# A change to a kernel

A Trainium2 kernel in Tile for eight cores. Each change is traced through the code before it is run; then its result is given, and at the end why.

## The inputs

From the reference program:

~~~python
kernel_name = 'mk_prb_d1_jaxref_r4_a5697a'
_drawn_inputs = setup_float32
def setup_float32(seed: int=0):
    np.random.seed(seed)
    _w = jnp.asarray
    def _L0_attn_setup():
        import jax, jax.numpy as jnp
        import numpy as np
        DIM = 256
        B, N = (8, 1024)
        EPS = 1e-06
        key = jax.random.key(0)
        k1, k2, k3, k4 = jax.random.split(key, 4)
        x = jax.random.normal(k1, (B, N, DIM), dtype=jnp.float32)
        s = 1.0 / np.sqrt(DIM)
        W_qkv = jax.random.uniform(k2, (3 * DIM, DIM), jnp.float32, -s, s)
        W_out = jax.random.uniform(k3, (DIM, DIM), jnp.float32, -s, s)
        b_out = jax.random.uniform(k4, (DIM,), jnp.float32, -s, s)
        return {'x': x, 'W_qkv': W_qkv, 'W_out': W_out, 'b_out': b_out}
    _L0_attn_in = _L0_attn_setup()
    def _L0_ffn_setup():
        import jax, jax.numpy as jnp
        import numpy as np
        B, T, C = (2, 128, 256)
        I = 1024
        E = 8
        K = 2
        key = jax.random.key(0)
        ks = jax.random.split(key, 8)
        s = 0.02
        return {'x': jax.random.normal(ks[0], (B, T, C), jnp.float32), 'Wr1': jax.random.normal(ks[1], (C, C // 4), jnp.float32) * s, 'br1': jnp.zeros((C // 4,), jnp.float32), 'Wr2': jax.random.normal(ks[2], (C // 4, E), jnp.float32) * s, 'br2': jnp.zeros((E,), jnp.float32), 'Ws1': jax.random.normal(ks[3], (C, I), jnp.float32) * s, 'bs1': jnp.zeros((I,), jnp.float32), 'Ws2': jax.random.normal(ks[4], (I, C), jnp.float32) * s, 'bs2': jnp.zeros((C,), jnp.float32), 'We1': jax.random.normal(ks[5], (E, C, I), jnp.float32) * s, 'be1': jnp.zeros((E, I), jnp.float32), 'We2': jax.random.normal(ks[6], (E, I, C), jnp.float32) * s, 'be2': jnp.zeros((E, C), jnp.float32)}
    _L0_ffn_in = _L0_ffn_setup()
    _d = {'L0_attn_x': _L0_attn_in['x'], 'L0_attn_W_qkv': _L0_attn_in['W_qkv'], 'L0_attn_W_out': _L0_attn_in['W_out'], 'L0_attn_b_out': _L0_attn_in['b_out'], 'L0_ffn_Wr1': _L0_ffn_in['Wr1'], 'L0_ffn_br1': _L0_ffn_in['br1'], 'L0_ffn_Wr2': _L0_ffn_in['Wr2'], 'L0_ffn_br2': _L0_ffn_in['br2'], 'L0_ffn_Ws1': _L0_ffn_in['Ws1'], 'L0_ffn_bs1': _L0_ffn_in['bs1'], 'L0_ffn_Ws2': _L0_ffn_in['Ws2'], 'L0_ffn_bs2': _L0_ffn_in['bs2'], 'L0_ffn_We1': _L0_ffn_in['We1'], 'L0_ffn_be1': _L0_ffn_in['be1'], 'L0_ffn_We2': _L0_ffn_in['We2'], 'L0_ffn_be2': _L0_ffn_in['be2']}
    _x0 = _d['L0_attn_x']
    _d['L0_attn_x'] = jax.random.normal(jax.random.fold_in(jax.random.key(0), 1), (8, 512, 256), dtype=_x0.dtype)
    del _x0
    return _d
def setup_float32(seed=0):
    import zlib
    import numpy as np
    out = dict(_drawn_inputs(seed))
    spreads = {'L0_ffn_br1': (0.0, 0.1),
     'L0_ffn_br2': (0.0, 0.1),
     'L0_ffn_bs1': (0.0, 0.1),
     'L0_ffn_bs2': (0.0, 0.1),
     'L0_ffn_be1': (0.0, 0.35),
     'L0_ffn_be2': (0.0, 0.1)}
    factors = {'L0_attn_W_qkv': 3.697, 'L0_attn_W_out': 3.624}
    for name, (base, spread) in spreads.items():
        noise = np.random.default_rng([zlib.crc32(name.encode()), seed]).standard_normal(out[name].shape)
        drawn = base * np.exp(spread * noise) if base else spread * noise
        out[name] = jnp.asarray(drawn.astype(out[name].dtype))
    for name, factor in factors.items():
        out[name] = (out[name] * factor).astype(out[name].dtype)
    return out
def setup_inputs():
    return {k: jnp.asarray(v).astype(jnp.bfloat16) for k, v in setup_float32(0).items()}
~~~

## The kernel

This version passes the check below.

~~~python
import concourse.bass as bass
from concourse import mybir
from concourse.libnrt import CoreAddress, get_dma_mask_from_physical, logical_to_physical_core_id
from concourse.masks import make_identity, make_upper_triangular
BF = mybir.dt.bfloat16
F32 = mybir.dt.float32
I32 = mybir.dt.int32
ALU = mybir.AluOpType
ACTF = mybir.ActivationFunctionType
AX = mybir.AxisListType
ET = mybir.EngineType
GROUPS = [list(range(8))]
E = 8
C2, POOL0, TS, NT = 118, 128, 32, 8
PLACES = (1, 2, 2, 1, 1, 1)
STARTS = [TS * sum(PLACES[:i]) for i in range(len(PLACES))]
SLOTS = POOL0 + TS * NT
MID = SLOTS // 2
FAR = 9000.0
def input_shard_spec():
    return {"L0_attn_x": (("core_a", "core_b", "hbm"), None, None)}
def kernel(tc, ins, outs):
    nc = tc.nc
    x = ins["L0_attn_x"]
    out = outs[0]
    mm = nc.tensor.matmul
    tr = nc.tensor.transpose
    V = nc.vector
    with (
        tc.manual_schedule(engines={ET.PE, ET.Activation, ET.DVE, ET.Pool}),
        tc.sbuf_pool(name="const", bufs=1) as cp,
        tc.sbuf_pool(name="work", bufs=4) as wp,
        tc.psum_pool(name="ph", bufs=3) as ph,
        tc.psum_pool(name="pa", bufs=1) as pa,
        tc.psum_pool(name="py", bufs=2) as py,
    ):
        xs = cp.tile([128, 4, 256], BF, name="xs")
        xv = x[0].rearrange("(t p) c -> p t c", p=128)
        nc.sync.dma_start(xs[:, 0, :], xv[:, 0, :])
        nc.scalar.dma_start(xs[:, 1, :], xv[:, 1, :])
        nc.sync.dma_start(xs[:, 2:4, :], xv[:, 2:4, :])
        wr1 = cp.tile([128, 2, 64], BF, name="wr1")
        nc.sync.dma_start(wr1[:], ins["L0_ffn_Wr1"].rearrange("(k p) j -> p k j", p=128))
        ws1 = cp.tile([128, 2, 1024], BF, name="ws1")
        nc.sync.dma_start(ws1[:], ins["L0_ffn_Ws1"].rearrange("(k p) i -> p k i", p=128))
        br1 = cp.tile([64, 1], BF, name="br1")
        nc.sync.dma_start(br1[:], ins["L0_ffn_br1"][:].unsqueeze(1))
        wr2 = cp.tile([65, 8], BF, name="wr2")
        nc.sync.dma_start(wr2[0:64, :], ins["L0_ffn_Wr2"][:, :])
        nc.sync.dma_start(wr2[64:65, :], ins["L0_ffn_br2"][:].unsqueeze(0))
        bs1 = cp.tile([128, 8], BF, name="bs1")
        nc.sync.dma_start(bs1[:], ins["L0_ffn_bs1"].rearrange("(p b) -> p b", b=8))
        wv = cp.tile([128, 2, 256], BF, name="wv")
        nc.sync.dma_start(wv[:], ins["L0_attn_W_qkv"][512:768, :].rearrange("(t p) c -> p t c", p=128))
        woT = cp.tile([128, 2, 256], BF, name="woT")
        nc.sync.dma_start_transpose(woT[:], ins["L0_attn_W_out"][:, :])
        ws2 = cp.tile([128, 8, 256], BF, name="ws2")
        nc.sync.dma_start(ws2[:], ins["L0_ffn_Ws2"].rearrange("(p b) c -> p b c", b=8))
        wqT = cp.tile([128, 2, 512], BF, name="wqT")
        nc.sync.dma_start_transpose(wqT[:], ins["L0_attn_W_qkv"][0:512, :])
        be1 = cp.tile([128, 8, 8], BF, name="be1")
        nc.sync.dma_start(be1[:], ins["L0_ffn_be1"].rearrange("e (p b) -> p e b", b=8))
        nc.scalar.preload_act_table(ACTF.Sqrt)
        warm = cp.tile([128, 512], BF, name="warm")
        V.memset(warm[:], 0.0)
        ident = cp.tile([128, 128], BF, name="ident")
        make_identity(nc, ident[:])
        utri = cp.tile([128, 128], BF, name="utri")
        make_upper_triangular(nc, utri[:], val=1.0, diag=False)
        iota8 = cp.tile([128, 8], F32, name="iota8")
        nc.gpsimd.iota(iota8[:], pattern=[[1, 8]], base=0, channel_multiplier=0, allow_small_or_imprecise_dtypes=True)
        riota = cp.tile([128, 8], F32, name="riota")
        nc.gpsimd.iota(riota[:], pattern=[[-1, 8]], base=7, channel_multiplier=0, allow_small_or_imprecise_dtypes=True)
        iota = cp.tile([128, SLOTS], BF, name="iota")
        nc.gpsimd.iota(iota[:], pattern=[[1, SLOTS]], base=1 - MID, channel_multiplier=0, allow_small_or_imprecise_dtypes=True)
        eps = cp.tile([128, 1], F32, name="eps")
        V.memset(eps[:], 1e-5)
        onesq = cp.tile([128, 128], BF, name="onesq")
        V.memset(onesq[:], 1.0)
        r1T = cp.tile([65, 512], BF, name="r1T")
        dsel = cp.tile([128, 4, SLOTS], BF, name="dsel")
        dgat = cp.tile([128, 4, SLOTS], BF, name="dgat")
        h2 = cp.tile([128, 8, 128], BF, name="h2")
        bsel = cp.tile([10, 128], BF, name="bsel")
        subv = cp.tile([128, 8], F32, name="subv")
        flov = cp.tile([128, 8], F32, name="flov")
        basev = cp.tile([128, 8], F32, name="basev")
        posv = cp.tile([128, 8], F32, name="posv")
        starts = cp.tile([128, 6], F32, name="starts")
        sizes = cp.tile([128, 6], F32, name="sizes")
        for c, (tile_, vals) in enumerate((
            (subv, [1e6, 1e6, float(C2), 0, 0, 0, 0, 0]),
            (flov, [0, 0, 0.5, 0, 0, 0, 0, 0]),
            (basev, [FAR + 1000.0, FAR + 1000.0, 0] + [float(C2)] * 5),
            (posv, [0] * 8),
            (starts, [float(v) for v in STARTS]),
            (sizes, [float(TS * v) for v in PLACES]),
        )):
            nc.gpsimd.memset(tile_[:], vals[-1])
            for i, v in enumerate(vals):
                if v != vals[-1]:
                    nc.gpsimd.memset(tile_[:, i : i + 1], v)
        b2 = cp.tile([10, 256], BF, name="b2")
        wvo = cp.tile([128, 2, 256], BF, name="wvo")
        xT = cp.tile([128, 2, 512], BF, name="xT")
        wup = py.tile([128, 2, 512], F32, name="wup", tag="y")
        for i in range(8):
            mm(wup[:, i % 2, :], warm[:, 0:128], warm[:], start=True, stop=True)
        xn = cp.tile([128, 4, 256], BF, name="xn")
        st = cp.tile([128, 4, 6], F32, name="st")
        mv = cp.tile([128, 4, 2], F32, name="mv")
        rstd = cp.tile([128, 4], F32, name="rstd")
        def stats(t):
            V.bn_stats(st[:, t, :], xs[:, t, :])
        def aggr(h):
            for t in (2 * h, 2 * h + 1):
                V.bn_aggr(mv[:, t, :], st[:, t, :])
            hv = slice(2 * h, 2 * h + 2)
            nc.scalar.activation(rstd[:, hv], mv[:, hv, 1], ACTF.Sqrt, bias=eps[:])
        def norm(h):
            hv = slice(2 * h, 2 * h + 2)
            V.reciprocal(rstd[:, hv], rstd[:, hv])
            for t in (2 * h, 2 * h + 1):
                V.tensor_scalar(xn[:, t, :], xs[:, t, :], mv[:, t, 0:1], rstd[:, t : t + 1], ALU.subtract, ALU.mult)
        def x_T(j, a, b):
            for t in range(a, b):
                for k in range(2):
                    tr(xtp[j][:, k, (t - a) * 128 : (t - a + 1) * 128], xn[:, t, k * 128 : (k + 1) * 128], ident[:])
        xtp = [ph.tile([128, 2, 128], BF, name=f"xtp{j}", tag="h") for j in range(2)]
        xtp.append(py.tile([128, 2, 256], BF, name="xtp2", tag="y"))
        stats(0)
        stats(1)
        aggr(0)
        stats(2)
        norm(0)
        x_T(0, 0, 1)
        nc.scalar.copy(xT[:, :, 0:128], xtp[0][:])
        x_T(1, 1, 2)
        stats(3)
        aggr(1)
        nc.scalar.preload_act_table(ACTF.Silu)
        V.tensor_copy(xT[:, :, 128:256], xtp[1][:])
        norm(1)
        nc.gpsimd.memset(r1T[64:65, :], 1.0)
        perm = cp.tile([1, 9], I32, name="perm")
        nc.gpsimd.memset(perm[:], 0)
        nc.gpsimd.dma_start(b2[0:8, :], ins["L0_ffn_be2"][:, :])
        nc.gpsimd.dma_start(b2[8:9, :], ins["L0_ffn_bs2"][:].unsqueeze(0))
        nc.gpsimd.dma_start(b2[9:10, :], ins["L0_attn_b_out"][:].unsqueeze(0))
        class Dense:
            def __init__(self, wa, wb, bias, last=True, rank=None):
                self.bias, self.last, self.hts, self.hps, self.yp = bias, last, {}, {}, None
                if rank is None:
                    self.w1 = lambda k, i: wa[:, k, i::8]
                    self.w2 = lambda i: wb[:, i, :]
                else:
                    self.w1 = lambda k, i: wa[:, bass.ds(rank, 1), k, i::8].squeeze(1)
                    self.w2 = lambda i: wb[:, bass.ds(rank, 1), i, :].squeeze(1)
            def fc1(self, i):
                hp = ph.tile([128, 512], F32, name="hp", tag="h")
                for k in range(2):
                    mm(hp[:], self.w1(k, i), xT[:, k, :], start=k == 0, stop=k == 1)
                self.act(i, hp[:])
            def fc1_part(self, i, a, b, hp=None):
                if a == 0:
                    self.hps[i] = ph.tile([128, 512], F32, name="hp", tag="h")[:] if hp is None else hp
                for k in range(2):
                    mm(self.hps[i][:, a:b], self.w1(k, i), xT[:, k, a:b], start=(a == 0 and k == 0), stop=k == 1, skip_group_check=True)
            def act(self, i, hp):
                h = wp.tile([128, 512], BF, name="h")
                nc.scalar.activation(h[:], hp, ACTF.Silu, bias=self.bias(i))
                self.hts[i] = h
            def fc2(self, i):
                if self.yp is None:
                    self.yp = py.tile([128, 4, 256], F32, name="yp", tag="y")
                for t in range(4):
                    mm(self.yp[:, t, :], self.hts[i][:, t * 128 : (t + 1) * 128], self.w2(i),
                       start=(i == 0 and t % 2 == 0), stop=(i == 7 and self.last), skip_group_check=True)
            def steps(self):
                out = []
                for i in range(10):
                    if i < 8:
                        out.append(lambda i=i: self.fc1(i))
                    if i >= 2:
                        out.append(lambda i=i: self.fc2(i - 2))
                return out
        acc = cp.tile([128, 4, 256], F32, name="acc")
        ob = cp.tile([128, 4, 256], BF, name="ob")
        sh = Dense(ws1, ws2, lambda i: bs1[:, i : i + 1])
        S = [lambda f=f, i=i: f(i) for f, i in (
            (sh.fc1, 4), (sh.fc1, 5), (sh.fc2, 0), (sh.fc2, 1), (sh.fc1, 6), (sh.fc2, 2), (sh.fc1, 7), (sh.fc2, 3),
            (sh.fc2, 4), (sh.fc2, 5), (sh.fc2, 6), (sh.fc2, 7))]
        pr = ph.tile([64, 512], F32, name="pr", tag="h")
        def router(a, b):
            for k in range(2):
                mm(pr[:, a:b], wr1[:, k, :], xT[:, k, a:b], start=(a == 0 and k == 0), stop=k == 1, skip_group_check=True)
        early = py.tile([128, 2, 512], F32, name="early", tag="y")
        def parts(blocks, a, b):
            for i in blocks:
                sh.fc1_part(i, a, b, early[:, i % 2, :] if i > 1 else None)
        router(0, 128)
        parts(range(4), 0, 128)
        router(128, 256)
        parts(range(2), 128, 256)
        x_T(2, 2, 4)
        parts(range(2, 4), 128, 256)
        V.tensor_copy(xT[:, :, 256:512], xtp[2][:])
        pw = pa.tile([128, 2, 256], F32, name="pw", tag="pl")
        for m in range(2):
            for k in range(2):
                mm(pw[:, m, :], wv[:, k, m * 128 : (m + 1) * 128], woT[:, k, :], start=k == 0, stop=k == 1)
        router(256, 512)
        V.memset(bsel[:], 0.0)
        V.tensor_copy(bsel[:, C2:POOL0], ident[0:10, 0:10])
        V.memset(h2[:, :, C2:POOL0], 0.0)
        V.tensor_scalar(r1T[0:64, :], pr[:], br1[:], 0.0, ALU.add, ALU.max)
        V.tensor_copy(wvo[:], pw[:])
        parts(range(4), 256, 512)
        for i in range(4):
            sh.act(i, sh.hps[i])
        pl = ph.tile([128, 4, 8], F32, name="pl", tag="h")
        for t in range(4):
            mm(pl[:, t, :], r1T[:, t * 128 : (t + 1) * 128], wr2[:], start=True, stop=True)
        lg = cp.tile([128, 4, 8], F32, name="lg")
        V.tensor_copy(lg[:], pl[:])
        mx = cp.tile([128, 4, 8], F32, name="mx")
        mi = cp.tile([128, 4, 8], mybir.dt.uint32, name="mi")
        for t in range(4):
            V.max(mx[:, t, :], lg[:, t, :])
        for t in range(4):
            V.max_index(mi[:, t, :], mx[:, t, :], lg[:, t, :])
        sm = cp.tile([128, 4, 8], F32, name="sm")
        V.tensor_tensor(sm[:], mx[:], mx[:, :, 0:1].to_broadcast([128, 4, 8]), ALU.subtract)
        mif = cp.tile([128, 4, 2], F32, name="mif")
        V.tensor_copy(mif[:], mi[:, :, 0:2])
        th = cp.tile([128, 4, 8], F32, name="th")
        nc.scalar.activation(th[:], sm[:], ACTF.Tanh, scale=0.5)
        sel = cp.tile([128, 2, 4, 8], F32, name="sel")
        iota8b = iota8[:].unsqueeze(1).to_broadcast([128, 4, 8])
        for j in range(2):
            V.tensor_tensor(sel[:, j], iota8b, mif[:, :, j : j + 1].to_broadcast([128, 4, 8]), ALU.is_equal)
        mb = cp.tile([128, 4, 8], BF, name="mb")
        V.tensor_tensor(mb[:], sel[:, 0], sel[:, 1], ALU.add)
        dn = cp.tile([128, 4, 8], F32, name="dn")
        V.tensor_scalar(dn[:], th[:], -1.0, 1.0, ALU.mult, ALU.add)
        V.reciprocal(dn[:], dn[:])
        for j in range(4):
            S[j]()
        pp = pa.tile([128, 5, 8], F32, name="pp", tag="pl")
        mm(pp[:, 0:4, :], utri[:], mb[:], start=True, stop=False, skip_group_check=True)
        for t in range(4):
            mm(pp[:, t + 1 : 5, :], onesq[:], mb[:, t : t + 1, :].to_broadcast([128, 4 - t, 8]), start=False, stop=t == 3, skip_group_check=True)
        S[4]()
        S[5]()
        S[6]()
        cnt = cp.tile([128, 5, 8], F32, name="cnt")
        V.tensor_copy(cnt[:], pp[:])
        ex = cp.tile([128, 4, 8], F32, name="ex")
        V.scalar_tensor_tensor(ex[:], th[:], 1.0, dn[:], ALU.add, ALU.mult)
        key = cp.tile([128, 8], F32, name="key")
        V.scalar_tensor_tensor(key[:], cnt[:, 4, :], 8.0, riota[:], ALU.mult, ALU.add)
        sme = cp.tile([128, 4], F32, name="sme")
        V.tensor_reduce(sme[:], ex[:], AX.X, ALU.add)
        cmp_ = cp.tile([128, 8, 8], F32, name="cmp_")
        V.tensor_tensor(cmp_[:], key[:].unsqueeze(1).to_broadcast([128, 8, 8]), key[:].unsqueeze(2).to_broadcast([128, 8, 8]), ALU.is_gt)
        V.reciprocal(sme[:], sme[:])
        rank = cp.tile([128, 8], F32, name="rank")
        V.tensor_reduce(rank[:], cmp_[:], AX.X, ALU.add)
        gd = cp.tile([128, 4], F32, name="gd")
        V.tensor_tensor(gd[:], ex[:, :, 0], ex[:, :, 1], ALU.subtract)
        R = cp.tile([128, 8, 8], F32, name="R")
        V.tensor_tensor(R[:], rank[:].unsqueeze(1).to_broadcast([128, 8, 8]), iota8[:].unsqueeze(2).to_broadcast([128, 8, 8]), ALU.is_equal)
        V.tensor_tensor(gd[:], gd[:], sme[:], ALU.mult)
        pe_ = cp.tile([1, 8, 8], F32, name="pe_")
        V.tensor_tensor(pe_[:], R[0:1], iota8[0:1].unsqueeze(1).to_broadcast([1, 8, 8]), ALU.mult)
        S[7]()
        S[8]()
        tp = cp.tile([128, 4], F32, name="tp")
        nc.scalar.activation(tp[:], gd[:], ACTF.Tanh, scale=0.25)
        nR = cp.tile([128, 8, 8], F32, name="nR")
        V.tensor_tensor(nR[:], R[:], cnt[:, 4, :].unsqueeze(1).to_broadcast([128, 8, 8]), ALU.mult)
        with nc.allow_low_precision(reason="small integers"):
            V.tensor_reduce(perm[:, 0:8], pe_[:], AX.X, ALU.add)
        _, er = nc.values_load_multi_w_load_instructions(
            perm[:, 0:3], engines=(ET.SP,), min_val=0, max_val=7,
            skip_runtime_bounds_check_because="a permutation of 0..7 built from compares")
        w1 = [cp.tile([128, 2, 1024], BF, name=f"w1_{r}") for r in range(9)]
        w2 = [cp.tile([128, 8, 256], BF, name=f"w2_{r}") for r in range(9)]
        def load(j, e, parts=(1, 2)):
            if 1 in parts:
                nc.sync.dma_start(w1[j][:], ins["L0_ffn_We1"][bass.ds(e, 1), :, :].rearrange("o (k p) i -> p (o k) i", p=128))
            if 2 in parts:
                nc.sync.dma_start(w2[j][:], ins["L0_ffn_We2"][bass.ds(e, 1), :, :].rearrange("o (p b) c -> p (o b) c", b=8))
        for r in (0, 2, 1):
            load(r, er[r])
        b1x = cp.tile([128, 8, 8, 8], F32, name="b1x")
        for r in range(E):
            nc.gpsimd.tensor_tensor(b1x[:, r], be1[:].rearrange("p e b -> p b e"), R[:, r, :].unsqueeze(1).to_broadcast([128, 8, 8]), ALU.mult)
        b1R = cp.tile([128, 8, 8], F32, name="b1R")
        nS = cp.tile([128, 8], F32, name="nS")
        V.tensor_reduce(nS[:], nR[:], AX.X, ALU.add)
        S[9]()
        exc = cp.tile([128, 8], F32, name="exc")
        V.tensor_tensor(exc[:], nS[:], subv[:], ALU.subtract)
        p12 = cp.tile([128, 2, 4], F32, name="p12")
        V.tensor_tensor(exc[:], exc[:], flov[:], ALU.max)
        V.tensor_scalar(p12[:, 0], tp[:], 0.5, 0.5, ALU.mult, ALU.add)
        V.tensor_scalar(p12[:, 1], tp[:], -0.5, 0.5, ALU.mult, ALU.add)
        dpos = cp.tile([128, 5, 6], F32, name="dpos")
        V.tensor_tensor(dpos[:], starts[:].unsqueeze(1).to_broadcast([128, 5, 6]), exc[:, 2:7].unsqueeze(2).to_broadcast([128, 5, 6]), ALU.subtract)
        step = cp.tile([128, 5, 6], F32, name="step")
        def place(r):
            V.scalar_tensor_tensor(step[:, r - 2], dpos[:, r - 2], posv[:, r : r + 1], sizes[:], ALU.is_lt, ALU.mult,
                                   accum_out=posv[:, r + 1 : r + 2])
        wj = cp.tile([128, 2, 4, 8], F32, name="wj")
        w = cp.tile([128, 4, 8], F32, name="w")
        place(2)
        for j in range(2):
            V.tensor_tensor(wj[:, j], sel[:, j], p12[:, j].unsqueeze(2).to_broadcast([128, 4, 8]), ALU.mult)
        place(3)
        V.tensor_tensor(w[:], wj[:, 0], wj[:, 1], ALU.add)
        place(4)
        S[10]()
        S[11]()
        sc = cp.tile([128, 2, 4], F32, name="sc")
        qT = cp.tile([128, 2, 512], BF, name="qT")
        kk = cp.tile([128, 4, 256], BF, name="kk")
        for h in range(2):
            pq = ph.tile([128, 2, 256], F32, name="pq", tag="h")
            for t in range(2):
                for k in range(2):
                    mm(pq[:, t, :], xT[:, k, (2 * h + t) * 128 : (2 * h + t + 1) * 128], wqT[:, k, 256:512], start=k == 0, stop=k == 1)
            V.tensor_scalar(kk[:, 2 * h : 2 * h + 2, :], pq[:], 0.0, 1e-6, ALU.max, ALU.add)
        for m in range(2):
            pq = ph.tile([128, 512], F32, name="pq", tag="h")
            for k in range(2):
                mm(pq[:], wqT[:, k, m * 128 : (m + 1) * 128], xT[:, k, :], start=k == 0, stop=k == 1)
            V.tensor_scalar(qT[:, m, :], pq[:], 0.0, 1e-6, ALU.max, ALU.add)
        V.tensor_reduce(b1R[:], b1x[:], AX.X, ALU.add)
        xk = cp.tile([128, 2, 256], BF, name="xk")
        pk = ph.tile([128, 2, 256], F32, name="pk", tag="h")
        for m in range(2):
            for t in range(4):
                mm(pk[:, m, :], xn[:, t, m * 128 : (m + 1) * 128], kk[:, t, :], start=t == 0, stop=t == 3)
        nc.scalar.copy(xk[:], pk[:])
        ks = cp.tile([128, 2], BF, name="ks")
        pks = pa.tile([128, 2], F32, name="pks", tag="pl")
        for m in range(2):
            for t in range(4):
                mm(pks[:, m : m + 1], kk[:, t, m * 128 : (m + 1) * 128], onesq[:, 0:1], start=t == 0, stop=t == 3)
        V.tensor_copy(ks[:], pks[:])
        def shared(t):
            V.tensor_tensor(acc[:, t, :], sh.yp[:, t, :], xs[:, t, :], ALU.add)
        offb = cp.tile([128, 8], F32, name="offb")
        tt = cp.tile([1, 5, 5], F32, name="tt")
        y8 = cp.tile([128, 8, 8], F32, name="y8")
        rt = cp.tile([1, 5], F32, name="rt")
        offE = cp.tile([128, 8], F32, name="offE")
        oh = cp.tile([1, 5, 6], F32, name="oh")
        sE = cp.tile([128, 4, 8], F32, name="sE")
        sx = cp.tile([128, 2, 32], F32, name="sx")
        pexp = cp.tile([1, 5], I32, name="pexp")
        s0 = cp.tile([128, 8], F32, name="s0")
        bump = cp.tile([128, 8], F32, name="bump")
        ovr = cp.tile([1, 8], F32, name="ovr")
        some = cp.tile([1, 8], F32, name="some")
        place(5)
        shared(0)
        place(6)
        V.tensor_scalar(some[:], exc[0:1, :], 0.0, None, ALU.is_gt)
        V.tensor_tensor(tt[:], posv[0:1, 3:8].unsqueeze(1).to_broadcast([1, 5, 5]), starts[0:1, 1:6].unsqueeze(2).to_broadcast([1, 5, 5]), ALU.is_le)
        V.tensor_tensor(offb[:], posv[:], basev[:], ALU.add)
        V.tensor_reduce(rt[:], tt[:], AX.X, ALU.add)
        V.tensor_tensor(y8[:], R[:].rearrange("p r e -> p e r"), offb[:].unsqueeze(1).to_broadcast([128, 8, 8]), ALU.mult)
        V.tensor_tensor(oh[:], rt[:].unsqueeze(2).to_broadcast([1, 5, 6]), iota8[0:1, 0:6].unsqueeze(1).to_broadcast([1, 5, 6]), ALU.is_equal)
        V.tensor_reduce(offE[:], y8[:], AX.X, ALU.add)
        V.tensor_tensor(oh[:], oh[:], perm[:, 2:8].unsqueeze(1).to_broadcast([1, 5, 6]), ALU.mult)
        shared(1)
        with nc.allow_low_precision(reason="small integers"):
            V.tensor_reduce(pexp[:], oh[:], AX.X, ALU.add)
        V.tensor_tensor(sE[:], cnt[:, 0:4, :], offE[:].unsqueeze(1).to_broadcast([128, 4, 8]), ALU.add)
        shared(2)
        V.tensor_tensor(sx[:], sel[:].rearrange("p j t e -> p j (t e)"),
                        sE[:].rearrange("p t e -> p (t e)").unsqueeze(1).to_broadcast([128, 2, 32]), ALU.mult)
        shared(3)
        _, et = nc.values_load_multi_w_load_instructions(
            pexp[:], engines=(ET.SP,), min_val=0, max_val=7, skip_runtime_bounds_check_because="an expert, from compares")
        b1s = cp.tile([128, NT // 4, 1024], BF, name="b1s")
        owner = [j for j, n in enumerate(PLACES) for _ in range(n)]
        for j in range(len(PLACES)):
            e = er[2] if j == 0 else et[j - 1]
            for n in range(NT):
                if owner[n] == j:
                    nc.sync.dma_start(b1s[TS * (n % 4) : TS * (n % 4 + 1), n // 4, :],
                                      ins["L0_ffn_be1"][bass.ds(e, 1), :].to_broadcast([TS, 1024]))
            if j:
                load(2 + j, e, (1,))
        for j in range(1, len(PLACES)):
            load(2 + j, et[j - 1], (2,))
        dj = cp.tile([128, 2, 4, SLOTS], BF, name="dj")
        def dispatch():
            for t in range(4):
                for j in range(2):
                    V.tensor_scalar(dj[:, j, t, :], iota[:], sc[:, j, t : t + 1], p12[:, j, t : t + 1], ALU.is_equal, ALU.mult)
            V.tensor_tensor(dgat[:], dj[:, 0], dj[:, 1], ALU.add)
            V.tensor_scalar(dsel[:], dgat[:], 0.0, None, ALU.is_gt)
            V.tensor_copy(dgat[:, :, C2 : C2 + 8], w[:])
            V.memset(dgat[:, :, C2 + 8 : POOL0], 1.0)
        wov = cp.tile([128, 4, 6], F32, name="wov")
        def overflow_flag():
            lim = cp.tile([1, 2, 8], F32, name="lim")
            V.tensor_tensor(lim[:, 0], riota[0:1, :], ovr[:], ALU.mult)
            V.scalar_tensor_tensor(lim[:, 1], iota8[0:1, :], -1.0, ovr[:], ALU.add, ALU.mult)
            flag = cp.tile([1, 2], I32, name="flag")
            with nc.allow_low_precision(reason="small integers"):
                V.tensor_reduce(flag[:], lim[:], AX.X, ALU.max)
            V.tensor_scalar(flag[:, 0:1], flag[:, 0:1], -1, 5, ALU.mult, ALU.add)
            return flag
        def overflow_gates():
            gov = cp.tile([128, 2, 4], F32, name="gov")
            V.tensor_scalar(gov[:], sc[:], SLOTS - MID + 0.5, None, ALU.is_gt)
            V.scalar_tensor_tensor(gov[:], sc[:], FAR + 900.0 - MID, gov[:], ALU.is_lt, ALU.mult)
            V.tensor_tensor(gov[:], gov[:], p12[:], ALU.mult)
            for j in range(2):
                V.tensor_tensor(wj[:, j], sel[:, j], gov[:, j].unsqueeze(2).to_broadcast([128, 4, 8]), ALU.mult)
            wo_ = cp.tile([128, 4, 8], F32, name="wo_")
            V.tensor_tensor(wo_[:], wj[:, 0], wj[:, 1], ALU.add)
            wox = cp.tile([128, 4, 6, 8], F32, name="wox")
            for t in range(4):
                V.tensor_tensor(wox[:, t], R[:, 2:8, :], wo_[:, t, :].unsqueeze(1).to_broadcast([128, 6, 8]), ALU.mult)
            V.tensor_reduce(wov[:].rearrange("p t r -> p (t r)"), wox[:].rearrange("p t r e -> p (t r) e"), AX.X, ALU.add)
        D0 = Dense(w1[0], w2[0], lambda i: b1R[:, 0, i : i + 1])
        S = D0.steps()
        S[0]()
        S[1]()
        mo = cp.tile([128, 2, 256], BF, name="mo")
        pk = ph.tile([128, 2, 256], F32, name="pk", tag="h")
        for m in range(2):
            for k in range(2):
                mm(pk[:, m, :], xk[:, k, m * 128 : (m + 1) * 128], wvo[:, k, :], start=k == 0, stop=k == 1)
        nc.scalar.copy(mo[:], pk[:])
        pd = pa.tile([128, 4], F32, name="pd", tag="pl")
        for t in range(4):
            for k in range(2):
                mm(pd[:, t : t + 1], qT[:, k, t * 128 : (t + 1) * 128], ks[:, k : k + 1], start=k == 0, stop=k == 1)
        z = cp.tile([128, 4], F32, name="z")
        V.tensor_scalar(z[:], pd[:], 1e-6, None, ALU.add)
        wR = cp.tile([128, 4, 2], F32, name="wR")
        wx = cp.tile([128, 4, 2, 8], F32, name="wx")
        V.tensor_reduce(s0[:], sx[:].rearrange("p j (t e) -> p (j t) e", e=8), AX.X, ALU.add)
        V.tensor_tensor(ovr[:], offb[0:1, :], nS[0:1, :], ALU.add)
        V.tensor_scalar(bump[:], s0[:], C2 - 0.5, float(POOL0 - C2), ALU.is_gt, ALU.mult)
        V.scalar_tensor_tensor(ovr[:], ovr[:], SLOTS - POOL0 + C2 + 0.5, some[:], ALU.is_gt, ALU.mult)
        V.reciprocal(z[:], z[:])
        V.scalar_tensor_tensor(sc[:].rearrange("p j t -> p (j t)"), s0[:], 1.0 - MID, bump[:], ALU.add, ALU.add)
        S[2]()
        S[3]()
        S[4]()
        patt = py.tile([128, 4, 256], F32, name="patt", tag="y")
        for t in range(4):
            for k in range(2):
                mm(patt[:, t, :], qT[:, k, t * 128 : (t + 1) * 128], mo[:, k, :], start=k == 0, stop=k == 1)
        dispatch()
        for t in range(4):
            V.tensor_tensor(wx[:, t], R[:, 0:2, :], w[:, t, :].unsqueeze(1).to_broadcast([128, 2, 8]), ALU.mult)
        V.tensor_reduce(wR[:].rearrange("p t r -> p (t r)"), wx[:].rearrange("p t r e -> p (t r) e"), AX.X, ALU.add)
        for t in range(4):
            V.scalar_tensor_tensor(acc[:, t, :], patt[:, t, :], z[:, t : t + 1], acc[:, t, :], ALU.mult, ALU.add)
        for j in range(5, 11):
            S[j]()
        xg = cp.tile([128, 2, SLOTS], BF, name="xg")
        def gather(m):
            gp = ph.tile([128, SLOTS], F32, name="gp", tag="h")
            for t in range(4):
                mm(gp[:], xn[:, t, m * 128 : (m + 1) * 128], dsel[:, t, :], start=t == 0, stop=t == 3)
            V.tensor_copy(xg[:, m, :], gp[:])
        gT = cp.tile([128, SLOTS // 128, 512], BF, name="gT")
        def gates_T(c0, c1):
            gps = ph.tile([128, c1 - c0, 512], BF, name="gps", tag="h")
            for c in range(c0, c1):
                for t in range(4):
                    tr(gps[:, c - c0, t * 128 : (t + 1) * 128], dgat[:, t, c * 128 : (c + 1) * 128], ident[:])
            V.tensor_copy(gT[:, c0:c1, :], gps[:])
        ys = cp.tile([128, SLOTS // 128, 256], BF, name="ys")
        hbs = {}
        def r2_fc1(g):
            hp = ph.tile([128, 4, 128], F32, name="hp", tag="h")
            for i in range(4):
                for k in range(2):
                    mm(hp[:, i, :], w1[2][:, k, 4 * g + i :: 8], xg[:, k, 0:POOL0], start=k == 0, stop=k == 1)
            hb = wp.tile([128, 4, 128], F32, name="hb", tag="hb")
            V.tensor_tensor(hb[:], hp[:], b1R[:, 2, 4 * g : 4 * g + 4].unsqueeze(2).to_broadcast([128, 4, 128]), ALU.add)
            hbs[g] = hb
        def r2_act(g):
            nc.scalar.activation(h2[:, 4 * g : 4 * g + 4, 0:C2], hbs[g][:, :, 0:C2], ACTF.Silu)
        def r2_fc2():
            y = pa.tile([128, 256], F32, name="y2", tag="pl")
            mm(y[:], bsel[:], b2[:], start=True, stop=False)
            for i in range(8):
                mm(y[:], h2[:, i, :], w2[2][:, i, :], start=False, stop=i == 7)
            V.tensor_copy(ys[:, 0, :], y[:])
        hq = cp.tile([128, NT // 4, 1024], BF, name="hq")
        h4 = cp.tile([128, NT // 4, 8, 128], BF, name="h4")
        def sm_fc1(b, g):
            hp = ph.tile([128, 512], F32, name="hp", tag="h")
            for k in range(2):
                for n in range(4):
                    o = n * TS
                    mm(hp[o : o + TS, :], xg[:, k, POOL0 + b * 128 + o : POOL0 + b * 128 + o + TS],
                       w1[2 + owner[4 * b + n]][:, k, g * 512 : (g + 1) * 512],
                       start=k == 0, stop=k == 1, tile_position=(0, o), skip_group_check=True)
            hb = wp.tile([128, 512], F32, name="hb", tag="hb")
            V.tensor_tensor(hb[:], hp[:], b1s[:, b, g * 512 : (g + 1) * 512], ALU.add)
            hbs[b, g] = hb
        def sm_act(b, g):
            nc.scalar.activation(hq[:, b, g * 512 : (g + 1) * 512], hbs[b, g][:], ACTF.Silu)
        def sm_T(b):
            pt = ph.tile([128, 8, 128], BF, name="ptq", tag="h")
            for i in range(8):
                tr(pt[:, i, :], hq[:, b, i::8], ident[:])
            V.tensor_copy(h4[:, b], pt[:])
        def sm_fc2(b):
            y = (ph if b else pa).tile([128, 256], F32, name="y4", tag="h" if b else "pl")
            for i in range(8):
                for n in range(4):
                    o = n * TS
                    mm(y[o : o + TS, :], h4[:, b, i, o : o + TS], w2[2 + owner[4 * b + n]][:, i, :],
                       start=i == 0, stop=i == 7, tile_position=(0, o), skip_group_check=True)
            V.tensor_copy(ys[:, 1 + b, :], y[:])
        yl = {}
        hh = cp.tile([128, 2, 8, 256], BF, name="hh")
        def r1_fc1(h, i):
            hp = ph.tile([128, 256], F32, name="hp", tag="h")
            for k in range(2):
                mm(hp[:], w1[1][:, k, i::8], xT[:, k, h * 256 : (h + 1) * 256], start=k == 0, stop=k == 1)
            nc.scalar.activation(hh[:, h, i, :], hp[:], ACTF.Silu, bias=b1R[:, 1, i : i + 1])
        def r1_fc1q(q, i):
            hp = ph.tile([128, 128], F32, name="hp", tag="h")
            for k in range(2):
                mm(hp[:], w1[1][:, k, i::8], xT[:, k, q * 128 : (q + 1) * 128], start=k == 0, stop=k == 1)
            nc.scalar.activation(hh[:, 1, i, (q - 2) * 128 : (q - 1) * 128], hp[:], ACTF.Silu, bias=b1R[:, 1, i : i + 1])
        def r1_fc2(t, i):
            if i == 0:
                yl[t] = (pa if t == 2 else py).tile([128, 256], F32, name="yl", tag="pl" if t == 2 else "y")
            mm(yl[t][:], hh[:, t // 2, i, (t % 2) * 128 : (t % 2 + 1) * 128], w2[1][:, i, :], start=i == 0, stop=i == 7)
        def final(t):
            V.scalar_tensor_tensor(ob[:, t, :], yl[t][:], wR[:, t, 1:2], acc[:, t, :], ALU.mult, ALU.add)
        def into_acc(t, psum, gate):
            V.scalar_tensor_tensor(acc[:, t, :], psum, wR[:, t, gate : gate + 1], acc[:, t, :], ALU.mult, ALU.add)
        S[11]()
        gather(0)
        S[12]()
        gather(1)
        S[13]()
        gates_T(0, 2)
        r2_fc1(0)
        S[14]()
        r2_fc1(1)
        S[15]()
        gates_T(2, 3)
        r2_act(0)
        r2_act(1)
        for t in range(3):
            into_acc(t, D0.yp[:, t, :], 0)
        r1_fc1(0, 0)
        r1_fc1(0, 1)
        r2_fc2()
        into_acc(3, D0.yp[:, 3, :], 0)
        r1_fc1(0, 2)
        sm_fc1(0, 0)
        sm_fc1(0, 1)
        r1_fc1(0, 3)
        sm_act(0, 0)
        sm_act(0, 1)
        for i in range(3):
            r1_fc2(0, i)
        sm_fc1(1, 0)
        sm_fc1(1, 1)
        flag = overflow_flag()
        r1_fc1(0, 4)
        sm_act(1, 0)
        sm_act(1, 1)
        for i in range(2):
            r1_fc2(1, i)
        sm_T(0)
        r1_fc1(0, 5)
        r1_fc2(1, 2)
        r1_fc2(0, 3)
        r1_fc2(1, 3)
        r1_fc1(0, 6)
        r1_fc2(0, 4)
        r1_fc2(1, 4)
        sm_T(1)
        lo, hi = (
            nc.values_load(flag[:, j : j + 1], engines=(ET.PE, ET.Activation, ET.DVE, ET.Pool, ET.SP), min_val=0, max_val=5 + j,
                           skip_runtime_bounds_check_because="ranks from compares of 0..7")
            for j in range(2)
        )
        r1_fc1(0, 7)
        r1_fc2(0, 5)
        r1_fc2(1, 5)
        r1_fc1q(2, 0)
        r1_fc2(0, 6)
        r1_fc2(1, 6)
        r1_fc2(0, 7)
        into_acc(0, yl[0][:], 1)
        r1_fc2(1, 7)
        def past(r):
            return nc.values_load(perm[:, bass.ds(r + 2, 1)], engines=(ET.SP,), min_val=0, max_val=7,
                                  skip_runtime_bounds_check_because="a permutation of 0..7, then 0")
        load(8, past(lo))
        with tc.If(hi > 0, preferred_fallthrough_block=True):
            overflow_gates()
            with tc.For_i(lo, hi) as rr:
                dd = Dense(w1[8], w2[8], lambda i: b1R[:, 2:8, i][:, bass.ds(rr, 1)])
                for f in dd.steps():
                    f()
                for t in range(4):
                    V.scalar_tensor_tensor(acc[:, t, :], dd.yp[:, t, :], wov[:, t, bass.ds(rr, 1)], acc[:, t, :], ALU.mult, ALU.add)
                load(8, past(rr + 1))
        for i in range(1, 4):
            r1_fc1q(2, i)
        sm_fc2(0)
        into_acc(1, yl[1][:], 1)
        sm_fc2(1)
        r1_fc1q(2, 4)
        comb = {}
        def combine(t, c):
            if t % 2 == 0 and c == 0:
                comb[t] = py.tile([128, 2, 256], F32, name="comb", tag="y")
                comb[t + 1] = comb[t]
            mm(comb[t][:, t % 2, :], gT[:, c, t * 128 : (t + 1) * 128], ys[:, c, :], start=(c == 0 and t % 2 == 0), stop=c == 2,
               skip_group_check=True)
        def add(t):
            V.tensor_tensor((ob if t < 2 else acc)[:, t, :], comb[t][:, t % 2, :], acc[:, t, :], ALU.add)
        for t in range(4):
            for c in range(2):
                combine(t, c)
            if t % 2:
                for u in (t - 1, t):
                    combine(u, 2)
                for u in (t - 1, t):
                    add(u)
                r1_fc1q(2, 4 + t)
                r1_fc1q(*((2, 6) if t == 1 else (3, 0)))
        for i in range(8):
            r1_fc2(2, i)
            if i < 7:
                r1_fc1q(3, i + 1)
        final(2)
        for n in range(2):
            cs = slice(n * 128, (n + 1) * 128)
            yh = py.tile([128, 128], F32, name="yh", tag="y")
            for i in range(8):
                mm(yh[:], hh[:, 1, i, 128:256], w2[1][:, i, cs], start=i == 0, stop=i == 7)
            V.scalar_tensor_tensor(ob[:, 3, cs], yh[:], wR[:, 3, 1:2], acc[:, 3, cs], ALU.mult, ALU.add)
        every = cp.tile([128, 8, 4, 256], BF, name="every")
        outv = out.rearrange("r (t p) c -> p r t c", p=128)
        pieces = [(t, t + 1) for t in range(4)]
        with tc.collective(replica_groups=GROUPS, shared_outs=[every[:]], sems=len(pieces)) as cc:
            for arm in tc.SwitchCoreId(engines=[ET.Pool, ET.SP], n=128):
                me = arm.logical % 8
                phys = [logical_to_physical_core_id(arm.logical - me + r, arm.node_id_4) for r in range(8)]
                to = CoreAddress.from_physical(phys[0])
                mask = [get_dma_mask_from_physical(p, phys[0]) for p in phys]
                if me == 0:
                    cc.wait_entry_barrier(synchronizes=[])
                for ch, (a, b) in enumerate(pieces):
                    if me:
                        cc.remote_dma(every[:, me, a:b, :], ob[:, a:b, :], remote_sem=cc.sems[ch], pid=to.pnc,
                                      routing_id=to.rid, dma_engine_mask=mask[me])
                    else:
                        nc.gpsimd.dma_start(outv[:, 0, a, :], ob[:, a, :])
                        cc.wait_inc(cc.sems[ch], sum(bin(mk).count("1") for mk in mask[1:]), acquire=[every[:, 1:8, a:b, :]])
                        for t in range(a, b):
                            nc.sync.dma_start(outv[:, 1:8, t, :], every[:, 1:8, t, :])
~~~

## The check

Each version is built for the chip and then run in the instruction-level simulator with its race detector on. The run must end, and the outputs must be finite and agree with the reference within bounds. A version can fail by a data race, a semaphore race, a deadlock, NaN or inf, wrong values, a read of memory that it has not written, or a refusal by the build. The simulator fills memory that was never written with NaN and refuses most reads of bytes that still belong to an earlier tile. Tile gives a tile its slot at its first write; tiles of one tag take their slots in the order in which the code first writes them, while other ready work may be reordered; a deadlock over slots is found when the kernel is built.

## Change 1, to the kernel above

~~~diff
--- before.py
+++ after.py
@@ -142,7 +142,7 @@
         V.tensor_copy(xT[:, :, 128:256], xtp[1][:])
         norm(1)
         nc.gpsimd.memset(r1T[64:65, :], 1.0)
-        perm = cp.tile([1, 9], I32, name="perm")
+        perm = cp.tile([1, 10], I32, name="perm")
         nc.gpsimd.memset(perm[:], 0)
         nc.gpsimd.dma_start(b2[0:8, :], ins["L0_ffn_be2"][:, :])
         nc.gpsimd.dma_start(b2[8:9, :], ins["L0_ffn_bs2"][:].unsqueeze(0))
@@ -284,8 +284,8 @@
         _, er = nc.values_load_multi_w_load_instructions(
             perm[:, 0:3], engines=(ET.SP,), min_val=0, max_val=7,
             skip_runtime_bounds_check_because="a permutation of 0..7 built from compares")
-        w1 = [cp.tile([128, 2, 1024], BF, name=f"w1_{r}") for r in range(9)]
-        w2 = [cp.tile([128, 8, 256], BF, name=f"w2_{r}") for r in range(9)]
+        w1 = [cp.tile([128, 2, 1024], BF, name=f"w1_{r}") for r in range(10)]
+        w2 = [cp.tile([128, 8, 256], BF, name=f"w2_{r}") for r in range(10)]
         def load(j, e, parts=(1, 2)):
             if 1 in parts:
                 nc.sync.dma_start(w1[j][:], ins["L0_ffn_We1"][bass.ds(e, 1), :, :].rearrange("o (k p) i -> p (o k) i", p=128))
@@ -296,7 +296,7 @@
         b1x = cp.tile([128, 8, 8, 8], F32, name="b1x")
         for r in range(E):
             nc.gpsimd.tensor_tensor(b1x[:, r], be1[:].rearrange("p e b -> p b e"), R[:, r, :].unsqueeze(1).to_broadcast([128, 8, 8]), ALU.mult)
-        b1R = cp.tile([128, 8, 8], F32, name="b1R")
+        b1R = cp.tile([128, 9, 8], F32, name="b1R")
         nS = cp.tile([128, 8], F32, name="nS")
         V.tensor_reduce(nS[:], nR[:], AX.X, ALU.add)
         S[9]()
@@ -336,7 +336,7 @@
             for k in range(2):
                 mm(pq[:], wqT[:, k, m * 128 : (m + 1) * 128], xT[:, k, :], start=k == 0, stop=k == 1)
             V.tensor_scalar(qT[:, m, :], pq[:], 0.0, 1e-6, ALU.max, ALU.add)
-        V.tensor_reduce(b1R[:], b1x[:], AX.X, ALU.add)
+        V.tensor_reduce(b1R[:, 0:8, :], b1x[:], AX.X, ALU.add)
         xk = cp.tile([128, 2, 256], BF, name="xk")
         pk = ph.tile([128, 2, 256], F32, name="pk", tag="h")
         for m in range(2):
@@ -406,7 +406,7 @@
             V.tensor_scalar(dsel[:], dgat[:], 0.0, None, ALU.is_gt)
             V.tensor_copy(dgat[:, :, C2 : C2 + 8], w[:])
             V.memset(dgat[:, :, C2 + 8 : POOL0], 1.0)
-        wov = cp.tile([128, 4, 6], F32, name="wov")
+        wov = cp.tile([128, 4, 7], F32, name="wov")
         def overflow_flag():
             lim = cp.tile([1, 2, 8], F32, name="lim")
             V.tensor_tensor(lim[:, 0], riota[0:1, :], ovr[:], ALU.mult)
@@ -428,7 +428,8 @@
             wox = cp.tile([128, 4, 6, 8], F32, name="wox")
             for t in range(4):
                 V.tensor_tensor(wox[:, t], R[:, 2:8, :], wo_[:, t, :].unsqueeze(1).to_broadcast([128, 6, 8]), ALU.mult)
-            V.tensor_reduce(wov[:].rearrange("p t r -> p (t r)"), wox[:].rearrange("p t r e -> p (t r) e"), AX.X, ALU.add)
+            for t in range(4):
+                V.tensor_reduce(wov[:, t, 0:6], wox[:, t], AX.X, ALU.add)
         D0 = Dense(w1[0], w2[0], lambda i: b1R[:, 0, i : i + 1])
         S = D0.steps()
         S[0]()
@@ -610,14 +611,18 @@
                                   skip_runtime_bounds_check_because="a permutation of 0..7, then 0")
         load(8, past(lo))
         with tc.If(hi > 0, preferred_fallthrough_block=True):
+            load(9, past(lo + 1))
             overflow_gates()
-            with tc.For_i(lo, hi) as rr:
-                dd = Dense(w1[8], w2[8], lambda i: b1R[:, 2:8, i][:, bass.ds(rr, 1)])
+            def past_pool(rr, j):
+                dd = Dense(w1[j], w2[j], lambda i: b1R[:, 2:9, i][:, bass.ds(rr, 1)])
                 for f in dd.steps():
                     f()
                 for t in range(4):
                     V.scalar_tensor_tensor(acc[:, t, :], dd.yp[:, t, :], wov[:, t, bass.ds(rr, 1)], acc[:, t, :], ALU.mult, ALU.add)
-                load(8, past(rr + 1))
+            past_pool(lo, 8)
+            with tc.For_i(lo + 1, hi) as rr:
+                past_pool(rr, 9)
+                load(9, past(rr + 1))
         for i in range(1, 4):
             r1_fc1q(2, i)
         sm_fc2(0)
~~~

### Trace

1. The diff, in order.
   - `perm` grows from [1, 9] to [1, 10] I32.
   - `w1` and `w2` grow from 9 to 10 tiles each.
   - `b1R` grows from [128, 8, 8] to [128, 9, 8], and its reduce now writes `b1R[:, 0:8, :]`.
   - `wov` grows from [128, 4, 6] to [128, 4, 7], and its one reduce becomes four, into `wov[:, t, 0:6]`.
   - In the `If`, `load(9, past(lo + 1))` is added. The body becomes `past_pool(rr, j)`, called once straight-line with (lo, 8) and then in `For_i(lo + 1, hi)` with j=9. The tail load moves to buffer 9. PSUM tags "h" and "y" and work tag "h" gain one more straight-line body.

2. `perm`. `nc.gpsimd.memset(perm[:], 0)` covers all ten words, and `V.tensor_reduce(perm[:, 0:8], ...)` fills 0..7. Words 8 and 9 stay 0, a valid expert. The extra word is written before any read. Closed.

3. Space. Each added pair costs 2·1024·2 + 8·256·2 = 8192 bytes per partition. Large groups in bytes:
   - Inputs up to `be1` come to about 14816.
   - Constants from `warm` through `b2` come to about 12832.
   - `wvo`, `xT`, `xn`, statistics and `perm` come to about 5344.
   - `acc` and `ob` take 6144.
   - Router smalls take about 2600.
   - Expert weights now take 10·8192 = 81920.
   - `b1x` and its neighbours take about 3040, and attention tiles about 5184.
   - Placement smalls take about 1150.
   - `b1s`, `dj` and the overflow tiles take about 11360.
   - `mo` through `h4` take about 15680.
   - `hh` takes 8192 and `every` 16384.
   - The work pool takes 4·1024 + 4·2048 = 12288.

   The sum is about 196900 bytes, near 192.3 KiB. The Trainium skill's SBUF page gives about 208 KiB usable on trn2 after the descriptor scratch, which is 212992 bytes. About 15.7 KiB is left. Closed, with more than 5 KiB to spare.

4. `b1R`. The source `b1x` is [128, 8, 8, 8] and reduces over its last axis to [128, 8, 8], the shape of `b1R[:, 0:8, :]`. Row 8 is never written. Who can read it? The only view that includes it is `b1R[:, 2:9, i]`, at offset 6. That needs rr=6, tested in step 6. Other reads use rows 0, 1 and 2.

5. `wov`. `wox[:, t]` is [128, 6, 8] and the output `wov[:, t, 0:6]` is [128, 6], fp32 in SBUF. Both are legal for VectorE, and the values equal those of the single reduce. Column 6 is unwritten; its only possible reader is again rr=6.

6. Loop range.
   - If m is the lowest overflowing rank, then max(riota·ovr) = 7−m, so lo = 5−(7−m) = m−2.
   - If M is the highest, hi = M−1. With no overflow, lo=5 and hi=0.
   - Ranks 0 and 1 cannot set `ovr`: `subv` is 1e6 there and `flov` 0, so `some` is 0.
   - Inside `If(hi > 0)`, 2 ≤ m ≤ M ≤ 7, hence 0 ≤ lo < hi ≤ 6.

   One overflow at rank 7: lo=5, hi=6, straight body at 5, loop from 6 to 6 with no trip. Overflow at ranks 3..7: lo=1, hi=6, straight body at 1, loop trips 2, 3, 4, 5. The last rr is 5, so offset 6 is never reached by an executed trip. Does an empty `For_i` run zero trips? A body that always ran once would read unwritten column 6 only when hi=6 and lo=5; for smaller hi it would add a zero gate. The loop's form is start, end, step, with the end exclusive, so zero trips is the natural reading. The code that emits it is not printed, and this stays a small risk on an overflow path.

7. Static bounds. `lo` has max 5, so lo+1 has max 6. If the builder bounds rr by either end, rr is at most 6.
   - `wov` offset 6 fits in 7 columns.
   - `b1R[:, 2:9, i]` offset 6 fits in 7 rows.
   - `past(rr + 1)` addresses perm word rr+3, at most 9, which fits in 10.
   - `past(lo + 1)` addresses at most 8.

   This is what the three enlarged shapes provide. Closed.

8. Expert pairing. `load(8, past(lo))` fetches perm[lo+2]; the straight body uses bias row 2+lo and gate `wov[..., lo]`, the same rank. `load(9, past(lo + 1))` fetches perm[lo+3]. The first trip has rr=lo+1 and uses bias row 2+rr = lo+3 and gate rr. Its tail load fetches perm[rr+3], the rank of rr+1. A middle trip repeats this. The last trip's load has no consumer, and its index is at most 8. Values agree.

9. Ordering of buffer 9. The DMA write precedes the matmul reads through `self.w1` and `self.w2`; the tail DMA overwrites after the trip's matmuls. Both accesses name tile `w1[9]` or `w2[9]`, so Tile tracks the dependencies and generates the semaphores. Registers: `lo` is loaded on all five named engines, so the ACT bias slice, the DVE gate slice and the SP address have it. With zero trips the fetched data is simply unread. No race appears.

10. PSUM slots. Could the extra straight body starve tag "y"? Before the `If`, `yl[0]` is consumed by `into_acc(0, yl[0][:], 1)`, so one of the two slots is free. `yl[1]` remains live because `into_acc(1, yl[1][:], 1)` follows the `If`. The straight body's `yp` uses the free slot and ends with four DVE reads. The loop's `yp` can take it again. A strict rotation would instead ask for the slot of `yl[1]` and never get it. The scheduler allocates from a free pool, so the freed slot is available. Tag "h" has three slots and no holder across the `If`: the last `hp` is read by `r1_fc1q(2, 0)` before it. Work tag "h" has four, with at most three live in `steps()`.

11. Matmul flags. Each `yp` starts with `start` on t=0 and t=2 at i=0, one per bank of two 256-column fp32 blocks. By the PSUM page of the Trainium skill a first matmul clears its bank's bits; the t=1 and t=3 writes then overwrite. The second body starts afresh the same way, after the DVE reads of the first.

12. Weighing. No certain fault is found. The riskiest access is the loop's `yp` beside the live `yl[1]`, closed by allocation from free slots after the straight body's `acc` updates. Next is an empty loop, closed by lo < hi and the exclusive end. The forecast is a pass.

Verdict before the run: it passes the check (chance of passing: 80 in 100).

### Result

The version deadlocked.

~~~text
concourse.bass_interp.DeadlockException: Deadlock detected!
Tile yp_970 (needed by I-932, BassTileConditionalBlock from kernel.py::613) is waiting for a slot of tag 'y' of pool 'py' (bufs=2); only 1 of that tag's slots is held (by yl_862), but this control-flow block can't start until as many are free as its body uses.
If the tiles on a line above must be live at the same time, raise bufs= for their tag or give some of them another tag.
Core 0, ins I-1137, InstMatmult from kernel.py::541 deadlocked waiting for instruction I-932, BassTileConditionalBlock from kernel.py::613 to start in instruction I-1137
Core 0, ins I-1137, InstMatmult from kernel.py::541 deadlocked waiting for instruction I-1111, InstMatmult from kernel.py::162 to start in instruction I-1137
Core 0, ins I-1137, InstMatmult from kernel.py::541 deadlocked waiting for instruction I-1012, InstMatmult from kernel.py::162 to start in instruction I-1137
Core 0, ins I-1138, InstMatmult from kernel.py::541 deadlocked waiting for instruction I-1137, InstMatmult from kernel.py::541 to start in instruction I-1138
Core 0, ins I-1139, InstActivation from kernel.py::542 deadlocked waiting for instruction I-1138, InstMatmult from kernel.py::541 to complete in instruction I-1139
Core 0, ins I-1139, InstActivation from kernel.py::542 deadlocked waiting for instruction I-932, BassTileConditionalBlock from kernel.py::613 to start in instruction I-1139
Core 0, ins I-1139, InstActivation from kernel.py::542 deadlocked waiting for instruction I-1111, InstMatmult from kernel.py::162 to start in instruction I-1139
Core 0, ins I-1139, InstActivation from kernel.py::542 deadlocked waiting for instruction I-
~~~

## Trying a fix

The message says that yp_970, needed by conditional block I-932, waits for a slot of tag 'y' (bufs=2) while yl_862 holds one, and that the block cannot start until as many are free as its body uses. Before the change the body made one yp; `past_pool(lo, 8)` beside the call in `For_i` makes two, so both slots must be free at entry. yl[0] is released by `into_acc(0, yl[0][:], 1)`. yl[1], likely yl_862, has its last read, `into_acc(1, yl[1][:], 1)`, after the `If`, so block and release wait for each other. Step 10 counted slots inside the body, not at entry. One repair is to release yl[1] before the block; moving its read up does so and keeps both bodies. The message's end is cut.

~~~diff
--- before.py
+++ after.py
@@ -607,4 +607,5 @@
         into_acc(0, yl[0][:], 1)
         r1_fc2(1, 7)
+        into_acc(1, yl[1][:], 1)
         def past(r):
             return nc.values_load(perm[:, bass.ds(r + 2, 1)], engines=(ET.SP,), min_val=0, max_val=7,
@@ -627,5 +628,4 @@
             r1_fc1q(2, i)
         sm_fc2(0)
-        into_acc(1, yl[1][:], 1)
         sm_fc2(1)
         r1_fc1q(2, 4)
~~~

After `r1_fc2(1, 7)` the accumulation of yl[1] is complete, so its read can be issued there, and no 'y' tile is live at the `If`. Two slots are then free for two yp. Tags of hp and h already exceeded their slot counts in one body, and nothing holds them across the entry. The sum into `acc` only changes its order, and SBUF space is unchanged. The remaining risk is the loop that starts at `lo + 1`, whose emitted bounds this deadlock may have hidden. Chance of passing: 86 in 100.

The patched version passed the check.

The run confirms that releasing yl[1] before the `If` lets the version pass; it was not run on a chip. The patch cures the fault and keeps both bodies. It gives up only the later place of that read, after `sm_fc2(0)`. "Step 10 counted slots inside the body, not at entry" is too strong: that step says "one of the two slots is free". Whether the overflow path ran is not shown. One `yp` shared by both bodies might be another repair.

## Why change 1 failed

The rule comes from the message: a control-flow block starts only when as many slots of a tag are free as its body uses. The language's `If` is scheduled as a discrete unit, so a release that has to follow it, as here under `tc.manual_schedule` with DVE listed, cannot help it start. Before the change the body had one `Dense`, hence one accumulator tile, and the one free slot was exactly enough.

On a chip. The build stops while the instructions are being ordered, so no program exists and nothing reaches a chip.

The trace in hindsight. Step 10 went wrong. It found the right pool, the right live tile and the one free slot, then reasoned that "the scheduler allocates from a free pool, so the freed slot is available" to the loop's `yp`. That assumed that the `If` could start with one slot free and hand it from the first `yp` to the second inside. It treated the block as ordinary straight code.

Comparing the body's two `Dense` objects, each of which reaches `if self.yp is None`, with the slots free at entry would have raised the question before the run.

Step 12 named this place as the riskiest and closed it on the same assumption. Step 3's rough total was not recounted by any run, though the patched version, with the same SBUF tiles, was built and passed. The empty loop of step 6 is not settled by the pass, as nothing printed shows that the overflow path was taken.

To carry over. When a change adds another PSUM or SBUF tile allocation inside a Tile `If` or loop body, or keeps another tile of the same tag live past that block, count the slots of that tag the whole block uses against those left free by tiles that stay live past it; do not count on reuse within the block to let it start with fewer. Slots can turn over inside a body, as the eight `hp` tiles of one `Dense` do on the three slots of tag "h", so the count asked for is not simply the number of allocations, but here two `yp` tiles asked for both "y" slots.
